# Start-up weight loads: finer first chunk of the `A` weights, reordered SP loads, and the matching PE waits

A Trainium2 kernel in raw Bass, reviewed for correctness before it was run.

## The reference

~~~python
import numpy as np
import jax
import jax.numpy as jnp
def _softmax(x, axis=-1):
    return jax.nn.softmax(x, axis=axis)
def _gelu(x):
    return jax.nn.gelu(x, approximate=True)
def _silu(x):
    return jax.nn.silu(x)
def _sigmoid(x):
    return jax.nn.sigmoid(x)
def _layernorm(x, axis=-1, eps=1e-05):
    m = jnp.mean(x, axis=axis, keepdims=True)
    v = jnp.var(x, axis=axis, keepdims=True)
    return (x - m) / jnp.sqrt(v + eps)
def _scatter_add(tgt, idx, src, axis=0):
    return tgt.at[idx].add(src)
def _segment_sum(src, seg, n):
    return jax.ops.segment_sum(src, seg, n)
kernel_name = 'mk_flamingo_gated_d1_seqx_r4_635fb9'
def setup_inputs(seed: int=0):
    np.random.seed(seed)
    _w = jnp.asarray
    def _rec_inputs():
        import jax
        import jax.numpy as jnp
        _rk = jax.random.key(seed)
        x = -0.0002928 + 1 * jax.random.normal(jax.random.fold_in(_rk, 1), (32, 128, 512), jnp.float32)
        _lenS = 128 - jax.random.randint(jax.random.fold_in(_rk, 7), (32,), 0, max(1, 128 // 4) + 1, jnp.int32)
        _lenS2 = 128 - jax.random.randint(jax.random.fold_in(_rk, 8), (32,), 0, max(1, 128 // 4) + 1, jnp.int32)
        _ctx_512P = jax.random.normal(jax.random.fold_in(_rk, 11), (32, 16, 128), jnp.float32)
        _ctx_512c = jax.random.dirichlet(jax.random.fold_in(_rk, 511), 0.3 * jnp.ones((16,), jnp.float32), (32, 128))
        _ctx_512t = jnp.einsum('bsk,bkd->bsd', _ctx_512c, _ctx_512P)
        _ctx_512t = _ctx_512t * jax.lax.rsqrt(jnp.mean(jnp.square(_ctx_512t)) + 1e-12) * 0.953939
        ctx_512 = 0.000227908 + 0.99994 * (_ctx_512t + 0.3 * jax.random.normal(jax.random.fold_in(_rk, 611), (32, 128, 128), jnp.float32))
        _g = jax.random.normal(jax.random.fold_in(_rk, 9001), (2, 1), jnp.float32)
        _g = jnp.sign(_g) * jnp.maximum(jnp.abs(_g), 1.0) + (_g == 0) * 1.0
        g_xattn = _g[0]
        g_ffn = _g[1]
        return (x, ctx_512, g_xattn, g_ffn)
    x, ctx_512, g_xattn, g_ffn = _rec_inputs()
    def _L0_xattn_setup():
        import jax, jax.numpy as jnp
        import numpy as np
        B, S, L = (2, 256, 256)
        DIM_Q, H, K, D_C, D_CQ, R = (512, 16, 128, 128, 384, 64)
        def _rope_tables(seq_len, dim, dtype):
            inv_freq = 1.0 / 10000.0 ** (jnp.arange(0, dim, 2, dtype=dtype) / dim)
            t = jnp.arange(seq_len, dtype=dtype)
            freqs = t[:, None] * inv_freq[None, :]
            sin = jnp.repeat(jnp.sin(freqs), 2, axis=-1)
            cos = jnp.repeat(jnp.cos(freqs), 2, axis=-1)
            return (sin, cos)
        def _rotate_half(x):
            h = x.shape[-1] // 2
            return jnp.concatenate([-x[..., h:], x[..., :h]], axis=-1)
        key = jax.random.key(seed)
        ks = jax.random.split(key, 8)
        s_in = 1.0 / np.sqrt(DIM_Q)
        s_k = 1.0 / np.sqrt(K)
        s_cq = 1.0 / np.sqrt(D_CQ)
        s_c = 1.0 / np.sqrt(D_C)
        return {'hidden_q': jax.random.normal(ks[0], (B, S, DIM_Q), jnp.float32), 'kv_c': jax.random.normal(ks[1], (B, L, D_C), jnp.float32), 'Wq': jax.random.normal(ks[2], (H * K, DIM_Q), jnp.float32) * s_in, 'w_kc_q': jax.random.normal(ks[3], (H, K, D_CQ), jnp.float32) * s_k, 'w_kc_kv': jax.random.normal(ks[4], (H, K, D_C), jnp.float32) * s_k, 'W_qr': jax.random.normal(ks[5], (H, D_CQ, R), jnp.float32) * s_cq / np.sqrt(R), 'W_kr': jax.random.normal(ks[6], (H, D_C, R), jnp.float32) * s_c, 'Wo': jax.random.normal(ks[7], (DIM_Q, H * K), jnp.float32) * s_k}
    _L0_xattn_all = _L0_xattn_setup()
    _L0_xattn_in = {k: v for k, v in _L0_xattn_all.items() if k in ('Wq', 'w_kc_q', 'w_kc_kv', 'W_qr', 'W_kr', 'Wo')}
    del _L0_xattn_all
    def _L0_ffn_setup():
        import jax, jax.numpy as jnp
        import numpy as np
        B, S, D = (4, 1024, 512)
        E, K, I, J = (8, 2, 352, 1408)
        CAP_FACTOR = 1.25
        STD = 0.02
        def _moe_routed(x_flat, router, w_up_gate, w_down):
            T, d = x_flat.shape
            logits = jnp.einsum('td,de->te', x_flat, router)
            topk_logits, sel = jax.lax.top_k(logits, K)
            cw = jax.nn.softmax(topk_logits, axis=-1).astype(x_flat.dtype)
            C = int(np.ceil(T * K / E * CAP_FACTOR))
            e_flat = sel.reshape(-1)
            oh = jax.nn.one_hot(e_flat, E, dtype=jnp.int32)
            pos_all = jnp.cumsum(oh, axis=0) - oh
            pos = jnp.take_along_axis(pos_all, e_flat[:, None], axis=1)[:, 0]
            valid = pos < C
            safe_pos = jnp.where(valid, pos, C)
            tok = jnp.repeat(jnp.arange(T), K)
            buf = jnp.zeros((E, C, d), x_flat.dtype).at[e_flat, safe_pos].set(x_flat[tok], mode='drop')
            gate_up = jnp.einsum('ecd,edm->ecm', buf, w_up_gate)
            gate, up = jnp.split(gate_up, [I], axis=-1)
            h = jax.nn.silu(gate) * up
            out_buf = jnp.einsum('eci,eid->ecd', h, w_down)
            gathered = out_buf[e_flat, jnp.minimum(safe_pos, C - 1)]
            gathered = gathered * valid[:, None].astype(x_flat.dtype)
            w = cw.reshape(-1)
            y = jnp.zeros((T, d), x_flat.dtype).at[tok].add(w[:, None] * gathered)
            return y
        def _shared_mlp(x_flat, shared_w_up_gate, shared_w_down):
            gu = jnp.einsum('td,dm->tm', x_flat, shared_w_up_gate)
            gate, up = jnp.split(gu, [J], axis=-1)
            return jnp.einsum('tm,md->td', jax.nn.silu(gate) * up, shared_w_down)
        key = jax.random.key(seed)
        kx, kr, ku, kd, ksu, ksd = jax.random.split(key, 6)
        x = jax.random.normal(kx, (B, S, D), dtype=jnp.float32)
        router = STD * jax.random.truncated_normal(kr, -3, 3, (D, E), dtype=jnp.float32)
        w_up_gate = STD * jax.random.truncated_normal(ku, -3, 3, (E, D, 2 * I), dtype=jnp.float32)
        w_down = STD * jax.random.truncated_normal(kd, -3, 3, (E, I, D), dtype=jnp.float32)
        shared_w_up_gate = STD * jax.random.truncated_normal(ksu, -3, 3, (D, 2 * J), dtype=jnp.float32)
        shared_w_down = STD * jax.random.truncated_normal(ksd, -3, 3, (J, D), dtype=jnp.float32)
        return {'x': x, 'router': router, 'w_up_gate': w_up_gate, 'w_down': w_down, 'shared_w_up_gate': shared_w_up_gate, 'shared_w_down': shared_w_down}
    _L0_ffn_all = _L0_ffn_setup()
    _L0_ffn_in = {k: v for k, v in _L0_ffn_all.items() if k in ('router', 'w_up_gate', 'w_down', 'shared_w_up_gate', 'shared_w_down')}
    del _L0_ffn_all
    return {'x': x, 'ctx_512': ctx_512, 'g_xattn': g_xattn, 'g_ffn': g_ffn, 'L0_xattn_Wq': _L0_xattn_in['Wq'], 'L0_xattn_w_kc_q': _L0_xattn_in['w_kc_q'], 'L0_xattn_w_kc_kv': _L0_xattn_in['w_kc_kv'], 'L0_xattn_W_qr': _L0_xattn_in['W_qr'], 'L0_xattn_W_kr': _L0_xattn_in['W_kr'], 'L0_xattn_Wo': _L0_xattn_in['Wo'], 'L0_ffn_router': _L0_ffn_in['router'], 'L0_ffn_w_up_gate': _L0_ffn_in['w_up_gate'], 'L0_ffn_w_down': _L0_ffn_in['w_down'], 'L0_ffn_shared_w_up_gate': _L0_ffn_in['shared_w_up_gate'], 'L0_ffn_shared_w_down': _L0_ffn_in['shared_w_down']}
def reference(x, ctx_512, g_xattn, g_ffn, L0_xattn_Wq, L0_xattn_w_kc_q, L0_xattn_w_kc_kv, L0_xattn_W_qr, L0_xattn_W_kr, L0_xattn_Wo, L0_ffn_router, L0_ffn_w_up_gate, L0_ffn_w_down, L0_ffn_shared_w_up_gate, L0_ffn_shared_w_down):
    import jax
    import jax.numpy as jnp
    def _L0_xattn_ref(hidden_q, kv_c, Wq, w_kc_q, w_kc_kv, W_qr, W_kr, Wo):
        import jax, jax.numpy as jnp
        import numpy as np
        B, S, L = (2, 256, 256)
        DIM_Q, H, K, D_C, D_CQ, R = (512, 16, 128, 128, 384, 64)
        def _rope_tables(seq_len, dim, dtype):
            inv_freq = 1.0 / 10000.0 ** (jnp.arange(0, dim, 2, dtype=dtype) / dim)
            t = jnp.arange(seq_len, dtype=dtype)
            freqs = t[:, None] * inv_freq[None, :]
            sin = jnp.repeat(jnp.sin(freqs), 2, axis=-1)
            cos = jnp.repeat(jnp.cos(freqs), 2, axis=-1)
            return (sin, cos)
        def _rotate_half(x):
            h = x.shape[-1] // 2
            return jnp.concatenate([-x[..., h:], x[..., :h]], axis=-1)
        b, s, _ = hidden_q.shape
        l = kv_c.shape[1]
        q_hk = (hidden_q @ Wq.T).reshape(b, s, H, K)
        q_big = jnp.einsum('bshk,hkq->bshq', q_hk, w_kc_q)
        sin, cos = _rope_tables(l, D_C, kv_c.dtype)
        kv_rope = kv_c * cos[None] + _rotate_half(kv_c) * sin[None]
        q_r = jnp.einsum('bshq,hqr->bhsr', q_big, W_qr)
        k_r = jnp.einsum('bld,hdr->bhlr', kv_rope, W_kr)
        scores = jnp.einsum('bhsr,bhlr->bhsl', q_r, k_r)
        attn = jax.nn.softmax(scores, axis=-1)
        ctx_c = jnp.einsum('bhsl,bld->bhsd', attn, kv_rope)
        ctx_lat = jnp.einsum('bhsd,hkd->bshk', ctx_c, w_kc_kv)
        out = ctx_lat.reshape(b, s, H * K) @ Wo.T
        return out
    def _L0_ffn_ref(x, router, w_up_gate, w_down, shared_w_up_gate, shared_w_down):
        import jax, jax.numpy as jnp
        import numpy as np
        B, S, D = (4, 1024, 512)
        E, K, I, J = (8, 2, 352, 1408)
        CAP_FACTOR = 1.25
        STD = 0.02
        def _moe_routed(x_flat, router, w_up_gate, w_down):
            T, d = x_flat.shape
            logits = jnp.einsum('td,de->te', x_flat, router)
            topk_logits, sel = jax.lax.top_k(logits, K)
            cw = jax.nn.softmax(topk_logits, axis=-1).astype(x_flat.dtype)
            C = int(np.ceil(T * K / E * CAP_FACTOR))
            e_flat = sel.reshape(-1)
            oh = jax.nn.one_hot(e_flat, E, dtype=jnp.int32)
            pos_all = jnp.cumsum(oh, axis=0) - oh
            pos = jnp.take_along_axis(pos_all, e_flat[:, None], axis=1)[:, 0]
            valid = pos < C
            safe_pos = jnp.where(valid, pos, C)
            tok = jnp.repeat(jnp.arange(T), K)
            buf = jnp.zeros((E, C, d), x_flat.dtype).at[e_flat, safe_pos].set(x_flat[tok], mode='drop')
            gate_up = jnp.einsum('ecd,edm->ecm', buf, w_up_gate)
            gate, up = jnp.split(gate_up, [I], axis=-1)
            h = jax.nn.silu(gate) * up
            out_buf = jnp.einsum('eci,eid->ecd', h, w_down)
            gathered = out_buf[e_flat, jnp.minimum(safe_pos, C - 1)]
            gathered = gathered * valid[:, None].astype(x_flat.dtype)
            w = cw.reshape(-1)
            y = jnp.zeros((T, d), x_flat.dtype).at[tok].add(w[:, None] * gathered)
            return y
        def _shared_mlp(x_flat, shared_w_up_gate, shared_w_down):
            gu = jnp.einsum('td,dm->tm', x_flat, shared_w_up_gate)
            gate, up = jnp.split(gu, [J], axis=-1)
            return jnp.einsum('tm,md->td', jax.nn.silu(gate) * up, shared_w_down)
        b, s, d = x.shape
        x_flat = x.reshape(b * s, d)
        routed = _moe_routed(x_flat, router, w_up_gate, w_down)
        shared = _shared_mlp(x_flat, shared_w_up_gate, shared_w_down)
        return (routed + shared).reshape(b, s, d)
    x = x + jnp.tanh(g_xattn[0]) * _L0_xattn_ref(_layernorm(x, axis=-1), ctx_512, L0_xattn_Wq, L0_xattn_w_kc_q, L0_xattn_w_kc_kv, L0_xattn_W_qr, L0_xattn_W_kr, L0_xattn_Wo)
    x = x + jnp.tanh(g_ffn[0]) * _L0_ffn_ref(_layernorm(x, axis=-1), L0_ffn_router, L0_ffn_w_up_gate, L0_ffn_w_down, L0_ffn_shared_w_up_gate, L0_ffn_shared_w_down)
    return x
_drawn_inputs = setup_inputs
def setup_inputs(seed=0):
    import zlib
    import numpy as np
    out = dict(_drawn_inputs(seed))
    spreads = {}
    factors = {'L0_ffn_router': 4.12, 'L0_ffn_w_up_gate': 3.584, 'L0_ffn_w_down': 3.594}
    for name, (base, spread) in spreads.items():
        noise = np.random.default_rng([zlib.crc32(name.encode()), seed]).standard_normal(out[name].shape)
        drawn = base * np.exp(spread * noise) if base else spread * noise
        out[name] = jnp.asarray(drawn.astype(out[name].dtype))
    for name, factor in factors.items():
        out[name] = (out[name] * factor).astype(out[name].dtype)
    return out
~~~

## The kernel before

This version passed the check below.

Parts that the change does not touch are left out, as marked.

~~~python
from contextlib import ExitStack
import concourse.bass as bass
from concourse import mybir
F32 = mybir.dt.float32
BF16 = mybir.dt.bfloat16
I32 = mybir.dt.int32
F16 = mybir.dt.float16
ALU = mybir.AluOpType
ACT = mybir.ActivationFunctionType
AX = mybir.AxisListType
P = 128
NB = 32
S = 128
D = 512
KT = D // P
H = 16
R = 64
DQ = 384
NPAIR = H // 2
UPB = 4
NU = NB * UPB
NG = NB // 2
EPS = 1e-5
RSQRT_SEED = float(0x5F3759DF)
RSQRT_OPS = 11
E = 8
I = 352
CAP = 1280
J = 1408
JT = J // P
SLICE = KT * 2 * P + D
PIECE = SLICE // 2
IT = 3
IW = [P, P, I - 2 * P]
XW = KT * 2 * I + IT * D
XPIECE = XW // 4
TPX = CAP // P
NS = E * TPX
IP = IT * P
TOKEN_MID = NB * S // 2
HI, LO = 0, 1
PASSES = ((HI, HI), (HI, LO), (LO, HI))
FIRST_STEP, LOOP_STEP, LOOPS, LAST_STEP = -24, 16, 5, 135
FFN_FIRST = 98
XS_STEP = 121
SEVEN_FIRST = 33
HALF = 256
M1, M2, M6, M7, M5, M4 = 1, 2, 3, 4, 5, 6
GATE_A, U2, U3, UP_B, U4, GATE_B, UP_A = 1, 2, 3, 4, 5, 6, 7
BODY = 16
def build(nc, x, kv_t, kv_n, gates, Wq, w_qk, W_qr, W_kr, w_kv, Wo_t, router, tables, w_shared, w_expert,
          route_const, token_ids, out):
    ctx = ExitStack()
    with ctx:
        def sem(name):
            return ctx.enter_context(nc.semaphore(name))
        def bank(name):
            return ctx.enter_context(nc.psum_tensor(name, [P, 512], F32))
        ARENA = 53200
        arena = ctx.enter_context(nc.sbuf_tensor("arena", [P, ARENA], F32))
# ... lines 61 to 137 left out
        stage = words(2 * H * (D // 2 + 32))
        wqk_sb = stage[:, 0:3 * H * P].rearrange("p (t h k) -> p t h k", t=3, h=H)
        wqr_sb = stage[:, 3 * H * P:3 * H * (P + R)].rearrange("p (t h r) -> p t h r", t=3, h=H)
        Wq_sb = M_region.rearrange("p (h d) -> p h d", h=H)
        A_w = halves(prob_region[:, 0:H * R]).rearrange("p (l h r) -> p l h r", l=2, h=H)
        Wq_w = [halves(r).rearrange("p (l h d) -> p l h d", l=2, h=H // 2) for r in (k_region[:, 4096:], stage[:, 0:4096])]
# ... lines 144 to 213 left out
        x1_d = nc.dram_tensor("x1_d", [NB, S, D], F32, kind="Internal").ap()
        xn2_d = nc.dram_tensor("xn2_d", [NB * S, 2 * D], BF16, kind="Internal").ap()
        y_d = nc.dram_tensor("y_d", [8, S, D], F32, kind="Internal").ap()
        xrow_d = nc.dram_tensor("xrow_d", [E * CAP, D], F32, kind="Internal").ap()
        const_in, table_in = sem("const_in"), sem("table_in")
        wa_in = [sem(f"wa_in{i}") for i in range(4)]
        wq_in = [sem(f"wq_in{i}") for i in range(4)]
        kr_in = sem("kr_in")
        wo_in = [sem(f"wo_in{i}") for i in range(4)]
# ... lines 223 to 296 left out
        def run_shared(step):
            for v in range(22, 89):
                step(v, None)
        def run_experts(eng, step, first=0, last=NS + 3):
            for k in range(first, 6):
                step(k, None)
            with eng.Fori(0, 3) as it:
                for k in range(6, 6 + 2 * TPX):
                    step(k, it)
            for k in range(6 + 6 * TPX, last):
                step(k, None)
        def attention_over(eng):
            for s, c in ((o_mm, NB), (x1_done, NB), (lg_mm, NB), (lg_up, NB), (xn2_ready, NB), (xn2_lo, NB),
                         (ropeN_step, 6 * NG)):
                eng.wait_ge(s, c)
            for p in range(2):
                for s in (x1_out, xn2_out):
                    eng.wait_ge(s[p], 16 * NB // 2)
        @block.sync
        def _(sp):
            def step(k, it):
                m = k % 8
                u = k + 3
                if within(u, NU):
                    wait(sp, share_lo, u + 1, 16, it)
                    if it is not None:
                        sp.sem_inc(turn_begun, 1)
                    sp.dma_start_transpose(pT[u % 4].rearrange("p l (h n) -> p (l h) n", h=4),
                                           share[u % 2].rearrange("p l n -> p (l n)")).then_inc(pT_in[u % 4], 16)
                if m == 1:
                    g = (k + 23) // 8
                    if within(g, NG):
                        wait(sp, ropeT_step, 5 * g, 10, it)
                        sp.dma_start(kvT_raw, kv_t[at(g, 2, it)]).then_inc(kvt_in, 16)
                if m == 5:
                    g = (k + 11) // 8
                    if within(g, NG):
                        wait(sp, ropeN_step, 6 * g, 12, it)
                        sp.dma_start(kvN_raw, kv_n[at(g, 2, it)]).then_inc(kvn_in, 16)
                if m == 0 and k // 8 - 2 < NG - 1:
                    turn_xn2(2 * (k // 8 - 2) + 1, it)
                if k % 4 == 0 and within(k // 4 - 1, NB):
                    b = k // 4 - 1
                    wait(sp, x1_done, b + 1, 4, it)
                    sp.dma_start(x1_d[at(b, 4, it)], x1[b % 4]).then_inc(x1_out[b % 2], 16)
                if m == 3:
                    g = k // 8 + 2
                    if within(g, NG):
                        for s in range(2):
                            wait(sp, xn1_lo, 2 * g + s + 1, 4, it)
                            if it is not None:
                                sp.sem_inc(turn_begun, 1)
                            sp.dma_start_transpose(
                                xT1[g % 2].rearrange("p l t n -> p (l t) n")[:, :, s * S:(s + 1) * S],
                                xn1_rows[s].rearrange("p l n -> p (l n)")).then_inc(xT1_in[g % 2], 16)
                if m == 4:
                    g = k // 8 + 3
                    if within(g, NG) and g > 0:
                        wait(sp, xn1_lo, 2 * g, 4, it)
                        sp.dma_start(x_ln, x_g[at(g, 2, it)]).then_inc(xln_in, 16)
                if m == 5:
                    g = k // 8 - 1
                    for b in (2 * g + 4, 2 * g + 5):
                        if within(b, NB):
                            wait(sp, x1_out[b % 2], 16 * (b // 2 - 1), 32, it)
                            wait(sp, xn2_ready, b - 3, 4, it)
                            sp.dma_start(x1[b % 4], x[at(b, 4, it)]).then_inc(xres_in[b % 2], 16)
                if m in (6, 7):
                    b = 2 * (k // 8 - 1) + m - 6
                    if within(b, NB):
                        wait(sp, xn2_lo, b + 1, 4, it)
                        sp.dma_start(xn2_b[at(b, 4, it)],
                                     xn2_rows[b % 2][:, 0:2, :].rearrange("p l n -> p (l n)"))\
                            .then_inc(xn2_out[b % 2], 16)
                if m == 6:
                    turn_xn2(2 * (k // 8 - 1), it)
                if -12 <= k < -8:
                    load_m(2 * (k + 12) + 8)
                    load_m(2 * (k + 12) + 9)
                if it is None and (k - FFN_FIRST) % 2 == 1 and within((k - FFN_FIRST + 1) // 2, 12):
                    load_wsh((k - FFN_FIRST + 1) // 2)
            def turn_xn2(b, it):
                if within(b, NB):
                    wait(sp, lg_mm, b if b <= NB - 4 else b - 1, 4, it)
                    if b == NB - 3:
                        sp.wait_ge(ct_mm, NU)
                    if it is not None:
                        sp.sem_inc(turn_begun, 1)
                    sp.dma_start_transpose(xT2(b).rearrange("p l t n -> p (l t) n"),
                                           xn2_rows[b % 2].rearrange("p l n -> p (l n)")).then_inc(xT2_in[b % 2], 16)
            x_g = x.rearrange("(g b) s d -> g s b d", b=2)
            xn2_b = xn2_d.rearrange("(b s) n -> b s n", b=NB)
            xn2_g = xn2_d.rearrange("(g r) n -> g r n", g=8)
            def load_xs(g, it, parts=range(4)):
                for i in parts:
                    sp.dma_start_transpose(xs[g % 2].rearrange("p l t n -> p (l t) n")[:, :, i * S:(i + 1) * S],
                                           xn2_g[at(g, 2, it), i * S:(i + 1) * S]).then_inc(xs_in[g % 2], 16)
            wo_h = Wo_t.rearrange("(h k) n -> h k n", h=H)
            def load_m(h):
                wait(sp, m_mm, h - 3, 0, None)
                sp.dma_start(mf_ring[:, h % 4, 0:D], wo_h[h]).then_inc(wo_in[h % 4], 16)
                sp.dma_start(mf_ring[:, h % 4, D:], w_kv[h]).then_inc(wo_in[h % 4], 16)
            def load_wsh(n):
                sp.wait_ge(m_mm, H)
                wait(sp, wsh_lo, n - 2, 0, None)
                sp.dma_start(wsh_raw[:, n % 3, :], w_shared[n // 2, :, (n % 2) * PIECE:(n % 2 + 1) * PIECE])\
                    .then_inc(wsh_in[n % 3], 16)
            def load_wx(n, it):
                wait(sp, wx_lo, n - 1, 8, it)
                sp.dma_start(wx_raw[:, n % 2, :], w_x[at(n // 4, 2, it), n % 4]).then_inc(wx_in[n % 2], 16)
            w_x = w_expert.rearrange("e p (r n) -> e r p n", r=4)
            w_qk4 = w_qk.rearrange("(t p) (c n) -> c p t n", t=3, c=4)
            W_qr4 = W_qr.rearrange("(t p) (c n) -> c p t n", t=3, c=4)
            def load_a(c):
                heads = slice(4 * c, 4 * c + 4)
                sp.dma_start(wqk_sb[:, :, heads, :].rearrange("p t h k -> p t (h k)"), w_qk4[c]).then_inc(wa_in[c], 16)
                sp.dma_start(wqr_sb[:, :, heads, :].rearrange("p t h r -> p t (h r)"), W_qr4[c]).then_inc(wa_in[c], 16)
            load_a(0)
            sp.dma_start(x_ln, x_g[0]).then_inc(xln_in, 16)
            load_a(1)
            step(-23, None)
            sp.dma_start(table_sb, tables).then_inc(table_in, 16)
            load_a(2)
            load_a(3)
            Wq_h = Wq.rearrange("(h k) d -> k h d", h=H)
            for c in range(4):
                heads = slice(4 * c, 4 * c + 4)
                sp.dma_start(Wq_sb[:, heads, :], Wq_h[:, heads, :]).then_inc(wq_in[c], 16)
            sp.dma_start(kr_stage, W_kr).then_inc(kr_in, 16)
            sp.dma_start(route_sb, route_const).then_inc(const_in, 16)
            sp.dma_start(token_sb, token_ids).then_inc(const_in, 16)
            sp.dma_start(gate_sb, gates).then_inc(const_in, 16)
            sp.dma_start(router_sb, router.rearrange("(t p) e -> p t e", t=KT)).then_inc(const_in, 16)
            for h in range(4):
                load_m(h)
            for k in range(-21, -12):
                step(k, None)
            for h in range(4, 8):
                load_m(h)
            run_steps(sp, step, XS_STEP - 1)
            sp.wait_ge(scored, NU // 2 - 4)
            sp.wait_ge(pr_mm, 8 * NG)
            for p in range(2):
                sp.wait_ge(xn2_out[p], 16 * 2)
            for k in range(XS_STEP, LAST_STEP + 1):
                step(k, None)
                if k < XS_STEP + 4:
                    load_xs(0, None, [k - XS_STEP])
            sp.wait_ge(ct_mm, NU)
            turn_xn2(NB - 1, None)
            for n in range(12, 15):
                load_wsh(n)
            x1_t = x1_d.rearrange("(g b) s d -> g s b d", b=4)
            y_t = y_d.rearrange("(g b) s d -> g s b d", b=4)
            attention_over(sp)
            load_xs(1, None)
            sp.dma_start(y_sb, x1_t[0]).then_inc(y_in, 16)
            for n in range(15, 2 * JT):
                load_wsh(n)
            sp.wait_ge(gu_mm, 11)
            load_xs(2, None)
            for t in range(4):
                sp.wait_ge(y_done, t + 1)
                sp.dma_start(y_d[t], y_sb[:, t, :]).then_inc(y_out, 16)
            sp.wait_ge(y_out, 64)
            sp.dma_start(y_sb, x1_t[1]).then_inc(y_in, 16)
            for r in range(4):
                load_wx(r, None)
            xrow_v = xrow_d.rearrange("(e c p) d -> e c p d", e=E, p=P)
            def expert_step(k, it):
                e = k // TPX + 1
                if k >= 0 and e < E and k % TPX in (0, 2, 4, 6):
                    load_wx(4 * e + k % TPX // 2, it)
                i = k + 2
                if within(i, NS):
                    wait(sp, xg_in[i % 4], 16 * (i // 4 + 1), 80, it)
                    if it is not None:
                        sp.sem_inc(turn_begun, 1)
                    sp.dma_start_transpose(xgT[i % 4].rearrange("p l t n -> p (l t) n"), xg[i % 4])\
                        .then_inc(xgT_in[i % 4], 16)
                i = k - 3
                if within(i, NS):
                    wait(sp, xo_up, i + 1, 20, it)
                    sp.dma_start(xrow_v[at(i // TPX, 2, it), i % TPX], xo[:, i % 4, :]).then_inc(xo_out[i % 4], 16)
                i = k - 1
                if within(i, NS):
                    wait(sp, xhl, i + 1, 20, it)
                    if it is not None:
                        sp.sem_inc(turn_begun, 1)
                    sp.dma_start_transpose(hxT[i % 4].rearrange("p l j n -> p (l j) n"),
                                           h_rows[i % 2].rearrange("p l n -> p (l n)")).then_inc(hxT_in[i % 4], 16)
            for k in range(-2, 1):
                expert_step(k, None)
            for t in range(4):
                sp.wait_ge(y_done, 4 + t + 1)
                sp.dma_start(y_d[4 + t], y_sb[:, t, :]).then_inc(y_out, 16)
            for k in range(1, 6 + 2 * TPX):
                expert_step(k, None)
                if k in (6, 10, 14, 18):
                    load_xs(3, None, [(k - 6) // 4])
                if k == 20:
                    sp.wait_ge(y_out, 16 * 8)
                    sp.dma_start(y_sb, y_t[0]).then_inc(y_in, 16)
            with sp.Fori(0, 2) as it:
                for k in range(6 + 2 * TPX, 6 + 4 * TPX):
                    expert_step(k, it)
            def load_raw(i):
                wait(sp, w_summed, 4 * (i - 1), 0, None)
                sp.dma_start(w_raw[i % 2].rearrange("p j t c n -> p (j t c n)"), w_shared[i, :, 0:KT * 2 * P])\
                    .then_inc(w_raw_in[i % 2], 16)
            sp.wait_ge(wsh_lo, 2 * JT)
            for k in range(6 + 6 * TPX, NS + 3):
                expert_step(k, None)
                if k in (71, 73, 75, 77, 79, 81):
                    load_raw((k - 71) // 2)
            def shared_step(v, it):
                g, m = v // JT, v % JT
                if v in (24, 26, 28, 31, 34):
                    load_raw(6 + (24, 26, 28, 31, 34).index(v))
                if v in (28, 32):
                    sp.wait_ge(y_out, 16 * (12 if v == 28 else 16))
                    sp.dma_start(y_sb, y_t[1] if v == 28 else x1_t[2]).then_inc(y_in, 16)
                if 24 <= v < 32:
                    t = v - 24
                    store_out(t, t, None)
                if v >= 34 and 1 <= m <= 4:
                    t = 4 * (g - 1) + m - 1
                    store_out(t, t, it)
                if v >= 34 and m == 5 and g < 8:
                    wait(sp, y_out, 16 * 4 * (g + 2), 128, it)
                    sp.dma_start(y_sb, x1_t[at(g, 2, it)]).then_inc(y_in, 16)
                if m == (2 if g == 3 else 0) and 3 <= g < 7:
                    wait(sp, gu_mm, 11 * g, 22, it)
# ... lines 530 to 538 left out
                sp.dma_start(out[t], y_sb[:, t % 4, :]).then_inc(y_out, 16)
            sp.wait_ge(y_out, 16 * 40)
        @block.tensor
        def _(pe):
            def step(k, it):
                m = k % 8
                u = k
                if within(u, NU):
                    b, hg = u // 4, u % 4
                    wait(pe, ct_lo, u + 1, 16, it)
                    if hg == 0:
                        wait(pe, x1_done, b - 1, 4, it)
                        if u == 0:
                            pe.wait_ge(m_lo, H)
                    n = 0
                    for h in range(4):
                        for a, w in PASSES:
                            mm = pe.matmul(o_bank[b % 2][:, :], lhsT=cT[u % 2][:, a, h, :], rhs=M_w[:, w, head_of(hg, h), :],
                                           start=(hg == 0 and n == 0), stop=(hg == 3 and n == 11))
                            n += 1
                    if hg == 3:
                        mm.then_inc(o_mm, 1)
                u = k + 2
                if within(u, NU):
                    g, b = u // 8, u // 4
                    wait(pe, pT_in[u % 4], 16 * (u // 4 + 1), 64, it)
                    wait(pe, ct_lo, u - 1, 16, it)
                    if u % 8 == 0:
                        wait(pe, ropeN_step, 6 * (g + 1), 12, it)
                    for n, (a, w) in enumerate(PASSES):
                        mm = pe.matmul(ctx_bank[u % 2][:, :], lhsT=kvN[g % 2][:, a, b % 2, :], rhs=pT[u % 4][:, w, :],
                                       start=(n == 0), stop=(n == 2))
                    mm.then_inc(ct_mm, 1)
                u = k + 6
                if within(u, NU) and u % 2 == 0:
                    g, b, hg = u // 8, u // 4, u % 4
                    wait(pe, exped, u, 16, it)
                    wait(pe, pr_lo, 6 if u == 0 else 8 * g + 2 * hg + 4, 16, it)
                    cols = slice((b % 2) * S, (b % 2 + 1) * S)
                    for i in range(4):
                        mp = 2 * hg + i
                        for n, (a, w) in enumerate(PASSES):
                            for s in range(2):
                                rows = slice(s * R, (s + 1) * R)
                                mm = pe.matmul(score_bank[s][:, i * S:(i + 1) * S], lhsT=qT[g % 2][rows, a, mp, cols],
                                               rhs=kT[g % 2][rows, w, mp, cols], start=(n == 0), stop=(n == 2))
                    mm.then_inc(scored, 1)
                q = k + 12
                if within(q, 8 * NG):
                    g, j = q // 8, q % 8
                    wait(pe, pr_lo, q if q >= 6 else q - 1, 16, it)
                    if q in (0, 1):
                        pe.wait_ge(b_lo, 4 + 4 * q)
                    if q == 1:
                        pe.wait_ge(kr_lo, 1)
                    if j == 0:
                        wait(pe, xT1_in[g % 2], 32 * (g // 2 + 1), 32, it)
                    if j == 1:
                        wait(pe, ropeT_step, 5 * (g + 1), 10, it)
                    for half in range(2):
                        mp = 2 * (j // 2) + half
                        cols = slice(mp * P, (mp + 1) * P)
                        o = piece_bank(q)[:, half * 256:(half + 1) * 256]
                        if j % 2 == 0:
                            for n in range(3 * KT):
                                t, (a, w) = n // 3, PASSES[n % 3]
                                mm = pe.matmul(o, lhsT=B_w[:, a, t, cols], rhs=xT1[g % 2][:, w, t, :],
                                               start=(n == 0), stop=(n == 3 * KT - 1))
                        else:
                            for n, (a, w) in enumerate(PASSES):
                                mm = pe.matmul(o, lhsT=Kr_w[:, a, cols], rhs=kvT[g % 2][:, w, :],
                                               start=(n == 0), stop=(n == 2))
                    mm.then_inc(pr_mm, 1)
                if -12 <= k < -4:
                    fuse_m(2 * (k + 12))
                    fuse_m(2 * (k + 12) + 1)
                misc(k, it)
            def misc(k, it):
                c = k // 8
                if k % 8 in (7, 1):
                    b = 2 * (c - 1) if k % 8 == 7 else 2 * c - 3
                    if within(b, NB - 2):
                        wait(pe, lg_up, b, 4, it)
                        route(b, m_bank, it)
            def route(b, bank, it):
                wait(pe, xT2_in[b % 2], 16 * (b // 2 + 1), 32, it)
                if b == 0:
                    pe.wait_ge(router_split, 5)
                for n in range(3 * KT):
                    mm = pe.matmul(bank[:, 0:3 * E], lhsT=xT2(b)[:, n // KT, n % KT, :],
                                   rhs=router_w[:, n % KT].rearrange("p w e -> p (w e)"),
                                   start=(n == 0), stop=(n == 3 * KT - 1))
                mm.then_inc(lg_mm, 1)
            def fuse_m(h):
                pe.wait_ge(wo_in[h % 4], 32 * (h // 4 + 1))
                if h < 2:
                    pe.wait_ge(b_lo, 5 + h)
                else:
                    pe.wait_ge(m_lo, h - 1)
                pe.matmul(o_bank[h % 2][:, :], lhsT=mf_ring[:, h % 4, D:], rhs=mf_ring[:, h % 4, 0:D],
                          start=True, stop=True).then_inc(m_mm, 1)
            for half in range(2):
                for h in range(8):
                    if h % 4 == 0:
                        pe.wait_ge(wa_in[2 * half + h // 4], 32)
                    for t in range(3):
                        mm = pe.matmul(ab_bank[half][:, h * R:(h + 1) * R], lhsT=wqk_sb[:, t, 8 * half + h, :],
                                       rhs=wqr_sb[:, t, 8 * half + h, :], start=(t == 0), stop=(t == 2))
                mm.then_inc(a_mm, 1)
            pe.wait_ge(table_in, 16)
            for k in range(FIRST_STEP, -12):
                step(k, None)
            for n in range(8):
                half, t = n // KT, n % KT
                if n in (0, 3):
                    pe.wait_ge(a_lo, 1 + n // 3)
                if t == 0:
                    for odd in range(2):
                        pe.wait_ge(wq_lo[odd], 4 * (half + 1))
                if n >= 4:
                    pe.wait_ge(b_lo, n - 3)
                for h in range(8):
                    for i, (a, w) in enumerate(PASSES):
                        mm = pe.matmul(ab_bank[(n + 2) % 4][:, h * R:(h + 1) * R],
                                       lhsT=Wq_w[half][:, a, h, t * P:(t + 1) * P], rhs=A_w[:, w, 8 * half + h, :],
                                       start=(i == 0), stop=(i == 2))
                mm.then_inc(b_mm, 1)
            pe.wait_ge(const_in, 64)
            def gate_up(v, it, parts=(0, 1)):
                g, m = v // JT, v % JT
                wait(pe, h_mul, v - 1, 22, it)
                if m == 0:
                    wait(pe, xs_in[g % 2], 64 * (g // 2 + 1), 64, it)
                if g == 0:
                    pe.wait_ge(wsh_lo, 2 * (m + 1))
                for c in parts:
                    dst = (gate_bank, up_bank)[c][v % 2]
                    for n in range(3 * KT):
                        t, (a, w) = n // 3, PASSES[n % 3]
                        col = t * 2 * P + c * P
                        mm = pe.matmul(dst[:, :], lhsT=wsh[m][:, a, col:col + P], rhs=xs[g % 2][:, w, t, :],
                                       start=(n == 0), stop=(n == 3 * KT - 1))
                if 1 in parts:
                    mm.then_inc(gu_mm, 1)
            def seven(v):
                g, m, n = v // JT, v % JT, v - SEVEN_FIRST
                def x_block(i, j):
                    return xs[g % 2][:, :, 2 * j:2 * j + 2, i * HALF:(i + 1) * HALF]
                def w_block(j, c):
                    return wsh[m][:, :, 0:KT * 2 * P].rearrange("p l (j t c k) -> p l j t c k", j=2, t=2, c=2)[:, :, j, :, c]
                def product(r, xb, wb):
                    for i in range(6):
                        t, (a, w) = i // 3, PASSES[i % 3]
                        mm = pe.matmul(seven_bank(n, r), lhsT=wb[:, a, t, :], rhs=xb[:, w, t, :], start=(i == 0),
                                       stop=(i == 5))
                    return mm
                xc, wc = combined[g % 2], w_seven[m]
                if n == 0:
                    pe.wait_ge(silu_done, v - 1)
                else:
                    pe.wait_ge(half_done, 7 * (n - 1) + U3)
                if m == 0:
                    pe.wait_ge(xs_in[g % 2], 64 * (g // 2 + 1))
                product(0, x_block(0, 0), w_block(0, 0)).then_inc(product_mm, 1)
                if n == 0:
                    pe.wait_ge(h_mul, v - 1)
                else:
                    pe.wait_ge(half_done, 7 * (n - 1) + U4)
                product(1, x_block(0, 1), w_block(1, 0)).then_inc(product_mm, 1)
                if m == 0:
                    pe.wait_ge(x_summed, 2 * (g - 2))
                if g == 3:
                    pe.wait_ge(seven_lo, m + 1)
                if n == 0:
                    pe.wait_ge(silu_done, v)
                else:
                    pe.wait_ge(half_done, 7 * (n - 1) + GATE_B)
                product(2, xc[:, :, 1], wc[:, :, 1]).then_inc(product_mm, 1)
                if n == 0:
                    pe.wait_ge(h_mul, v)
                else:
                    pe.wait_ge(half_done, 7 * (n - 1) + UP_A)
                product(3, xc[:, :, 2], wc[:, :, 2]).then_inc(product_mm, 1)
                pe.wait_ge(m1_up, n + 1)
                product(4, xc[:, :, 0], wc[:, :, 0]).then_inc(product_mm, 1)
                if v < 8 * JT - 1:
                    down(v - 1, None)
                pe.wait_ge(half_done, 7 * n + GATE_A)
                product(5, x_block(1, 1), wc[:, :, 3]).then_inc(product_mm, 1)
                pe.wait_ge(half_done, 7 * n + U2)
                product(6, xc[:, :, 3], w_block(1, 1)).then_inc(gu_mm, 1)
                if v == 8 * JT - 1:
                    down(v - 1, None)
            def down(v, it):
                g, m = v // JT, v % JT
                wait(pe, h_lo, v + 1, 22, it)
                for t in range(4):
                    if m == 0 and v > 0:
                        wait(pe, y_done, 4 * g - 3 + t, 8, it)
                    for n, (a, w) in enumerate(PASSES):
                        mm = pe.matmul(acc_bank[t][:, :], lhsT=hsh[v % 2][:, a, t * P:(t + 1) * P],
                                       rhs=wsh[m][:, w, KT * 2 * P:], start=(m == 0 and n == 0),
                                       stop=(m == JT - 1 and n == 2))
                    if v == 8 * JT - 1:
                        mm.then_inc(acc_mm, 1)
                if m == JT - 1 and v < 8 * JT - 1:
                    mm.then_inc(acc_mm, 1)
            for k in range(-12, NU - 1):
                step(k, None)
            gate_up(0, None)
            step(NU - 1, None)
# ... lines 750 to 833 left out
        def _(act):
# ... lines 835 to 886 left out
            def upper_piece(q, it):
                if within(q, 8 * NG):
                    wait(act, pr_mm, q + 1, 16, it)
                    g, j = q // 8, q % 8
                    jp = slice(2 * (j // 2), 2 * (j // 2) + 2)
                    dst = (qT, kT)[j % 2][g % 2]
                    if q == 9:
# ... lines 894 to 900 left out
            def split_wx(n, it):
# ... lines 902 to 905 left out
                act.copy(wx[e % 2][:, HI, r * XPIECE:(r + 1) * XPIECE], wx_raw[:, n % 2, :]).then_inc(wx_hi, 1)
            def upper_a(half):
                act.wait_ge(a_mm, half + 1)
                act.copy(A_w[:, HI, 8 * half:8 * half + 8, :].rearrange("p h r -> p (h r)"),
                         ab_bank[half][:, :]).then_inc(a_hi, 1)
            def upper_wq(h):
                if h % 4 == 0:
                    act.wait_ge(wq_in[h // 4], 16)
                act.copy(Wq_w[h // 8][:, HI, h % 8, :], Wq_sb[:, h, :]).then_inc(wq_hi, 1)
            def upper_b(n):
                act.wait_ge(b_mm, n + 1)
# ... lines 917 to 1005 left out
        def _(dve):
            def lower(dst, src, hi):
                return dve.tensor_tensor(dst, src, hi, ALU.subtract)
            def step(k, it):
# ... lines 1010 to 1052 left out
                if within(q, 8 * NG):
                    wait(dve, pr_hi, q + 1, 16, it)
                    g, j = q // 8, q % 8
                    jp = slice(2 * (j // 2), 2 * (j // 2) + 2)
                    dst = (qT, kT)[j % 2][g % 2]
                    lower(dst[:, LO, jp, :], piece_bank(q)[:, :].rearrange("p (m n) -> p m n", m=2),
# ... lines 1059 to 1095 left out
            def rsqrt_link(i, g2, g1, it):
                has2, has1 = within(g2, NG), within(g1, NG)
                cols = slice(0 if has2 else 2, 4 if has1 else 2)
                v, y, n = var_eps[:, cols], rstd[:, cols], newton[:, cols]
                if i == 1:
# ... lines 1101 to 1134 left out
            def norm_2(s, g2, g1, it):
                if within(g2, NG):
# ... lines 1137 to 1139 left out
                    dve.tensor_scalar(xn2[:, s, :], x1[b % 4], mean_var[:, s, 0:1], rstd[:, s:s + 1],
                                      ALU.subtract, ALU.mult).then_inc(xn2_ready, 1)
            def lower_a(half):
                dve.wait_ge(a_hi, half + 1)
                lower(A_w[:, LO, 8 * half:8 * half + 8, :].rearrange("p h r -> p (h r)"), ab_bank[half][:, :],
                      A_w[:, HI, 8 * half:8 * half + 8, :].rearrange("p h r -> p (h r)")).then_inc(a_lo, 1)
            def lower_wq(h):
                dve.wait_ge(wq_hi, h + 1)
                lower(Wq_w[h // 8][:, LO, h % 8, :], Wq_sb[:, h, :], Wq_w[h // 8][:, HI, h % 8, :])\
                    .then_inc(wq_lo[0], 1)
            def lower_b(n):
                dve.wait_ge(b_hi, n + 1)
                cols = slice((n // KT) * 512, (n // KT + 1) * 512)
                lower(B_w[:, LO, n % KT, cols], ab_bank[(n + 2) % 4][:, :], B_w[:, HI, n % KT, cols]).then_inc(b_lo, 1)
            for k in range(FIRST_STEP, -14):
# ... lines 1155 to 1265 left out
            def low_hot(r):
                c, rows = r // 2, slice(r % 2 * 16, r % 2 * 16 + 16)
                dve.tensor_tensor(low_is[:, c, rows, :], ramp_up[:, 0:P].unsqueeze(1).broadcast_to([P, 16, P]),
                                  slot_low[:, c, rows].unsqueeze(2).broadcast_to([P, 16, P]),
                                  ALU.is_equal).then_inc(onehots, 1)
            def high_hot(r):
                c, rows = r // 2, slice(r % 2 * 16, r % 2 * 16 + 16)
                link(dve.tensor_tensor(high_is[:, c, rows, :],
                                       ramp_up[:, 0:NS].unsqueeze(1).broadcast_to([P, 16, NS]),
# ... lines 1275 to 1283 left out
            def lower_wsh(n):
                dve.wait_ge(wsh_hi, n + 1)
                cols = slice((n % 2) * PIECE, (n % 2 + 1) * PIECE)
                lower(wsh[n // 2][:, LO, cols], wsh_raw[:, n % 3, :], wsh[n // 2][:, HI, cols]).then_inc(wsh_lo, 1)
            attention_over(dve)
# ... lines 1289 to 1398 left out
        def _(pool):
# ... lines 1400 to 1459 left out
            def lower_wsh(n):
                pool.wait_ge(wsh_hi, n + 1)
                cols = slice((n % 2) * PIECE, (n % 2 + 1) * PIECE)
                pool.tensor_tensor(wsh[n // 2][:, LO, cols], wsh_raw[:, n % 3, :], wsh[n // 2][:, HI, cols],
                                   ALU.subtract).then_inc(wsh_lo, 1)
# ... lines 1465 to 1469 left out
            for h in range(1, H, 2):
                pool.wait_ge(wq_hi, h + 1)
                pool.tensor_tensor(Wq_w[h // 8][:, LO, h % 8, :], Wq_sb[:, h, :], Wq_w[h // 8][:, HI, h % 8, :],
                                   ALU.subtract).then_inc(wq_lo[1], 1)
            pool.wait_ge(const_in, 64)
# ... lines 1475 to 1480 left out
            def lower_wx(n, it):
                e, cols = n // 4, slice((n % 4) * XPIECE, (n % 4 + 1) * XPIECE)
                wait(pool, wx_hi, n + 1, 8, it)
                pool.tensor_tensor(wx[e % 2][:, LO, cols], wx_raw[:, n % 2, :], wx[e % 2][:, HI, cols],
# ... lines 1485 to 1565 left out
def kernel(**inputs):
# ... lines 1567 to 1585 left out
    arrays = {
# ... lines 1587 to 1589 left out
        "gates": np.ascontiguousarray(np.broadcast_to(np.concatenate([f["g_xattn"], f["g_ffn"]]), (P, 2))),
        "Wq": f["L0_xattn_Wq"],
        "w_qk": np.ascontiguousarray(f["L0_xattn_w_kc_q"].transpose(2, 0, 1).reshape(DQ, H * P)),
        "W_qr": np.ascontiguousarray(f["L0_xattn_W_qr"].transpose(1, 0, 2).reshape(DQ, H * R)),
# ... lines 1594 to 1605 left out
    args = [nc.dram_tensor(k, a.shape, mybir.dt.from_np(a.dtype), kind="ExternalInput").ap()
            for k, a in arrays.items()]
    out = nc.dram_tensor("result", (NB, S, D), F32, kind="ExternalOutput").ap()
# ... lines 1609 to 1612 left out
~~~

## The change

The change lets TensorE start the fused `w_qk`·`W_qr` products sooner. It loads head 0 of the first weight chunk on its own, so the first product waits for two small transfers instead of four heads of data. The remaining three heads follow, and PE waits for them before head 1. `A` chunks 2 and 3 and the first `Wq` chunk move ahead of the rope inputs and tables, so weights arrive in the order the preamble uses them.

~~~diff
--- before.py
+++ after.py
@@ -406,23 +406,29 @@
                 sp.dma_start(wx_raw[:, n % 2, :], w_x[at(n // 4, 2, it), n % 4]).then_inc(wx_in[n % 2], 16)
             w_x = w_expert.rearrange("e p (r n) -> e r p n", r=4)
             w_qk4 = w_qk.rearrange("(t p) (c n) -> c p t n", t=3, c=4)
             W_qr4 = W_qr.rearrange("(t p) (c n) -> c p t n", t=3, c=4)
-            def load_a(c):
+            def load_a(c, first=0, n=4):
+                heads = slice(4 * c + first, 4 * c + first + n)
+                sp.dma_start(wqk_sb[:, :, heads, :].rearrange("p t h k -> p t (h k)"),
+                             w_qk4[c][:, :, first * P:(first + n) * P]).then_inc(wa_in[c], 16)
+                sp.dma_start(wqr_sb[:, :, heads, :].rearrange("p t h r -> p t (h r)"),
+                             W_qr4[c][:, :, first * R:(first + n) * R]).then_inc(wa_in[c], 16)
+            def load_wq(c):
                 heads = slice(4 * c, 4 * c + 4)
-                sp.dma_start(wqk_sb[:, :, heads, :].rearrange("p t h k -> p t (h k)"), w_qk4[c]).then_inc(wa_in[c], 16)
-                sp.dma_start(wqr_sb[:, :, heads, :].rearrange("p t h r -> p t (h r)"), W_qr4[c]).then_inc(wa_in[c], 16)
-            load_a(0)
+                sp.dma_start(Wq_sb[:, heads, :], Wq_h[:, heads, :]).then_inc(wq_in[c], 16)
+            Wq_h = Wq.rearrange("(h k) d -> k h d", h=H)
+            load_a(0, 0, 1)
+            load_a(0, 1, 3)
+            load_a(1)
             sp.dma_start(x_ln, x_g[0]).then_inc(xln_in, 16)
-            load_a(1)
+            load_a(2)
+            load_a(3)
+            load_wq(0)
             step(-23, None)
             sp.dma_start(table_sb, tables).then_inc(table_in, 16)
-            load_a(2)
-            load_a(3)
-            Wq_h = Wq.rearrange("(h k) d -> k h d", h=H)
-            for c in range(4):
-                heads = slice(4 * c, 4 * c + 4)
-                sp.dma_start(Wq_sb[:, heads, :], Wq_h[:, heads, :]).then_inc(wq_in[c], 16)
+            for c in range(1, 4):
+                load_wq(c)
             sp.dma_start(kr_stage, W_kr).then_inc(kr_in, 16)
             sp.dma_start(route_sb, route_const).then_inc(const_in, 16)
             sp.dma_start(token_sb, token_ids).then_inc(const_in, 16)
             sp.dma_start(gate_sb, gates).then_inc(const_in, 16)
@@ -640,8 +646,10 @@
             for half in range(2):
                 for h in range(8):
                     if h % 4 == 0:
                         pe.wait_ge(wa_in[2 * half + h // 4], 32)
+                    if half == 0 and h == 1:
+                        pe.wait_ge(wa_in[0], 64)
                     for t in range(3):
                         mm = pe.matmul(ab_bank[half][:, h * R:(h + 1) * R], lhsT=wqk_sb[:, t, 8 * half + h, :],
                                        rhs=wqr_sb[:, t, 8 * half + h, :], start=(t == 0), stop=(t == 2))
                 mm.then_inc(a_mm, 1)
~~~

## The check

The check is the build for the chip, then a run in the instruction-level simulator with its race detector on. The run must end, and the outputs must be finite and agree with the reference within bounds. The ways it can end:

A. it passes
B. a data race: two accesses to the same memory (SBUF, PSUM or DRAM) that nothing orders, a PSUM bank conflict among them
C. a semaphore race: a wait that different increments can meet, or an increment or clear that is not ordered with a wait and can change what the wait sees
D. deadlock or hang: instructions wait on each other for ever, whether the build finds the cycle, the simulator stops, or the run times out
E. NaN or inf turns up in an output or on the way
F. wrong values: finite, but they differ from the reference by more than the check allows
G. a read of memory that was never written or still holds another tile's data, or an access out of bounds
H. the build refuses the kernel: no space, an operand or instruction that the hardware rules do not allow, or a check of the builder such as low-precision accumulation
I. the chip stops the program with an error

## The review, before the run

**Slices and layouts.** `load_a(c, first, n)` writes heads `4c+first` to `4c+first+n`. The source is `w_qk4[c][:, :, first * P:(first + n) * P]`. Each chunk of `w_qk4` is 512 columns, or four heads of 128. Each chunk of `W_qr4` is 256 columns, or four heads of 64. Calls `(0, 0, 1)` and `(0, 1, 3)` cover heads 0 and 1–3 exactly once. The defaults reproduce the old transfer. Merging `(h k)` stays contiguous, including for a single head. Safe.

**Reordering on SP.** The moved transfers carry no wait in either version. `step(-23, None)` issues only the first `kvT_raw` load, whose threshold is zero. `Wq_h` is now defined before `load_wq` first runs. `Wq_sb` lies in `M_region`, apart from `stage`, and its load was already unguarded, so issuing it earlier adds no conflict in the visible code. `xln_in`, `kvt_in`, `table_in` and `wq_in[c]` keep their totals. No deadlock: nothing on SP waits here, and every PE threshold is reachable.

**PSUM.** `ab_bank[0]` is written by the same matmuls in the same order with the same flags. The extra PE wait falls between complete head groups. Numerics are unchanged.

**Counts on `wa_in`.** `wa_in[1]` to `wa_in[3]` each get two transfers of 16 and a wait for 32, which is the whole total. That wait proves both operands landed.

`wa_in[0]` now gets four transfers:
- `wqk` head 0, +16
- `wqr` head 0, +16
- `wqk` heads 1–3, +16
- `wqr` heads 1–3, +16

The total is 64. PE first runs `pe.wait_ge(wa_in[2 * half + h // 4], 32)` for head 0, then the added `pe.wait_ge(wa_in[0], 64)` before head 1. The second wait is exact. The first takes half of what may be in flight.

SP issues all four with no wait between them, so nothing orders the last two to start after the first two finish. The Trainium skill, in "DMA: Bandwidth & Descriptors", says a transfer's 16 counts come from engines that finish independently. It also says that two transfers in flight on one semaphore can meet a threshold before the earlier one has landed.

Here eight engines could each finish all four transfers, giving 8 × 4 = 32, while the other eight have not delivered head 0. Counting only whole completions, the third and fourth transfers would also make 32. PE may then read `wqk_sb[:, t, 0, :]` or `wqr_sb[:, t, 0, :]` while they are being written. Issue order on one queue does not order completion.

The old code avoided this: one semaphore per chunk, always awaited at its full total. Most of the file does the same. `wo_in[h % 4]`, `wsh_in[n % 3]` and `wx_in[n % 2]` refill a slot only after its previous load was consumed. `const_in` is awaited at 64 by PE.

**Evidence the other way.** The SP wait on `x1_out[b % 2]` looks similar. At step 8c+5 it asks for 16c on the even semaphore, while the store issued at 8c+4 makes c+1 issued. That version passed, so the detector may credit same-queue transfers in order. That case differs: the two stores are eight steps apart, and the protected access is another transfer on the same queue. In the change, four transfers start back to back and a different engine consumes the data.

**Least trusted place.** The wait for 32 on `wa_in[0]` before head 0. A separate semaphore for the head-0 pair, awaited at 32, would remove the ambiguity. The race detector should object at this wait. If it does not, in-order completion in the simulator would give correct values.

Chances: A 27%, B 9%, C 59%, D 1%, E 0.5%, F 1%, G 1%, H 1%, I 0.5%.

Forecast: C

## The result

The version failed with a semaphore race.

~~~text
SemaphoreRace: PE (I-1537) waits for semaphore $102 wa_in0 >= 32, which can be met by SP (I-52) (incremented it to 16), SP (I-53) (incremented it to 32) and also by SP (I-54) (incremented it to 48), SP (I-55) (incremented it to 64): on hardware the wait may pass after either.
~~~

## The repair

A later version passed the same check. Against the failing version:

~~~diff
--- before.py
+++ after.py
@@ -210,18 +210,19 @@
         acc_bank = [o_bank[0], o_bank[1], t_bank, c_bank]
         gate_bank = [score_bank[0], p_bank]
         up_bank = [score_bank[1], m_bank]
         xd_bank = [o_bank[0], o_bank[1]]
         x1_d = nc.dram_tensor("x1_d", [NB, S, D], F32, kind="Internal").ap()
         xn2_d = nc.dram_tensor("xn2_d", [NB * S, 2 * D], BF16, kind="Internal").ap()
         y_d = nc.dram_tensor("y_d", [8, S, D], F32, kind="Internal").ap()
         xrow_d = nc.dram_tensor("xrow_d", [E * CAP, D], F32, kind="Internal").ap()
         const_in, table_in = sem("const_in"), sem("table_in")
+        wa_first = sem("wa_first")
         wa_in = [sem(f"wa_in{i}") for i in range(4)]
         wq_in = [sem(f"wq_in{i}") for i in range(4)]
         kr_in = sem("kr_in")
         wo_in = [sem(f"wo_in{i}") for i in range(4)]
         a_mm, a_hi, a_lo, b_mm, b_hi, b_lo = sem("a_mm"), sem("a_hi"), sem("a_lo"), sem("b_mm"), sem("b_hi"), sem("b_lo")
         kr_hi, kr_lo = sem("kr_hi"), sem("kr_lo")
         wq_hi, wq_lo = sem("wq_hi"), [sem("wq_lo_even"), sem("wq_lo_odd")]
         m_mm, m_hi, m_lo = sem("m_mm"), sem("m_hi"), sem("m_lo")
         tanh_done = sem("tanh_done")
@@ -404,21 +405,21 @@
             def load_wx(n, it):
                 wait(sp, wx_lo, n - 1, 8, it)
                 sp.dma_start(wx_raw[:, n % 2, :], w_x[at(n // 4, 2, it), n % 4]).then_inc(wx_in[n % 2], 16)
             w_x = w_expert.rearrange("e p (r n) -> e r p n", r=4)
             w_qk4 = w_qk.rearrange("(t p) (c n) -> c p t n", t=3, c=4)
             W_qr4 = W_qr.rearrange("(t p) (c n) -> c p t n", t=3, c=4)
             def load_a(c, first=0, n=4):
                 heads = slice(4 * c + first, 4 * c + first + n)
                 sp.dma_start(wqk_sb[:, :, heads, :].rearrange("p t h k -> p t (h k)"),
-                             w_qk4[c][:, :, first * P:(first + n) * P]).then_inc(wa_in[c], 16)
+                             w_qk4[c][:, :, first * P:(first + n) * P]).then_inc(wa_first if n == 1 else wa_in[c], 16)
                 sp.dma_start(wqr_sb[:, :, heads, :].rearrange("p t h r -> p t (h r)"),
-                             W_qr4[c][:, :, first * R:(first + n) * R]).then_inc(wa_in[c], 16)
+                             W_qr4[c][:, :, first * R:(first + n) * R]).then_inc(wa_first if n == 1 else wa_in[c], 16)
             def load_wq(c):
                 heads = slice(4 * c, 4 * c + 4)
                 sp.dma_start(Wq_sb[:, heads, :], Wq_h[:, heads, :]).then_inc(wq_in[c], 16)
             Wq_h = Wq.rearrange("(h k) d -> k h d", h=H)
             load_a(0, 0, 1)
             load_a(0, 1, 3)
             load_a(1)
             sp.dma_start(x_ln, x_g[0]).then_inc(xln_in, 16)
             load_a(2)
@@ -639,22 +640,22 @@
                 pe.wait_ge(wo_in[h % 4], 32 * (h // 4 + 1))
                 if h < 2:
                     pe.wait_ge(b_lo, 5 + h)
                 else:
                     pe.wait_ge(m_lo, h - 1)
                 pe.matmul(o_bank[h % 2][:, :], lhsT=mf_ring[:, h % 4, D:], rhs=mf_ring[:, h % 4, 0:D],
                           start=True, stop=True).then_inc(m_mm, 1)
             for half in range(2):
                 for h in range(8):
-                    if h % 4 == 0:
+                    if half == 0 and h == 0:
+                        pe.wait_ge(wa_first, 32)
+                    elif h % 4 == 0 or (half == 0 and h == 1):
                         pe.wait_ge(wa_in[2 * half + h // 4], 32)
-                    if half == 0 and h == 1:
-                        pe.wait_ge(wa_in[0], 64)
                     for t in range(3):
                         mm = pe.matmul(ab_bank[half][:, h * R:(h + 1) * R], lhsT=wqk_sb[:, t, 8 * half + h, :],
                                        rhs=wqr_sb[:, t, 8 * half + h, :], start=(t == 0), stop=(t == 2))
                 mm.then_inc(a_mm, 1)
             pe.wait_ge(table_in, 16)
             for k in range(FIRST_STEP, -12):
                 step(k, None)
             for n in range(8):
                 half, t = n // KT, n % KT
~~~

## Which parts matter

Each of these was run through the same check:

- only the part of the repair at lines 219 to 219 (from `wa_in = [sem(f"wa_in{i}") for i in range(4)]`) of the failing version: failed with a semaphore race, as before
- the repair without its part at lines 413 to 415 (from `w_qk4[c][:, :, first * P:(first + n) * P]).then_inc(wa_in[c], 16)`) of the failing version: deadlocked ("DeadlockException: Deadlock detected! / simulate(): machine quiescent with 72 timeline(s) still parked — deadlock: /   core 0 I-14744: parked on SemWait { wait: SyncWait { sync_type: semaphore, id: 116, ant_name: Some("a_mm"), wait_mode: sem_ge_imm, wait_value: Some(1), wait_reg: None }, receive_overhead_ns: 8 }")
- the repair without its part at lines 648 to 651 (from `if h % 4 == 0:`) of the failing version: deadlocked ("DeadlockException: Deadlock detected! / simulate(): machine quiescent with 72 timeline(s) still parked — deadlock: /   core 0 I-14744: parked on SemWait { wait: SyncWait { sync_type: semaphore, id: 116, ant_name: Some("a_mm"), wait_mode: sem_ge_imm, wait_value: Some(1), wait_reg: None }, receive_overhead_ns: 8 }")

## Why

The fault is that head 0's wait asks for only part of the count that may be in flight on its semaphore. After the change `load_a(0, 0, 1)` and `load_a(0, 1, 3)` each start two transfers, and all four end in `.then_inc(wa_in[c], 16)` with `c` equal to 0. SP places no wait between them, so `wa_in[0]` can rise to 4 × 16 = 64.

PE reaches `pe.wait_ge(wa_in[2 * half + h // 4], 32)` at `half` 0, `h` 0. It then multiplies `wqk_sb[:, t, 0, :]` by `wqr_sb[:, t, 0, :]`. The wait is meant to prove that the two head-0 transfers have landed, but any 32 of the 64 counts meet it.

The tool's message is this sum. Only these two calls raise `wa_in[0]`. Counted in issue order, I-52 and I-53 are the `wqk` and `wqr` transfers of head 0, at 16 and 32. I-54 and I-55 are those of heads 1–3, at 48 and 64. The checker says the wait "can be met by" the first pair "and also by" the second, so passing it does not show which pair finished.

The Trainium skill, "DMA: Bandwidth & Descriptors", gives the mechanism. A transfer's 16 counts come from DMA engines that finish independently, and a later transfer's early counts can fill in for an earlier transfer's missing ones. Eight engines done with all four transfers give 8 × 4 = 32 while the other eight may still owe head-0 data.

The added `pe.wait_ge(wa_in[0], 64)` before head 1 is exact, because 64 is the whole total. It comes too late to protect head 0. The waits on `wa_in[1]` to `wa_in[3]` are also exact: two transfers each, awaited at 32.

The repair has three parts that work together:
- `wa_first = sem("wa_first")` creates a separate semaphore.
- `.then_inc(wa_first if n == 1 else wa_in[c], 16)` moves the head-0 pair onto it. Only `load_a(0, 0, 1)` has `n == 1`.
- PE waits for `wa_first` at 32 before head 0, and for `wa_in[0]` at 32 before head 1.

Both semaphores now total 32 and are awaited at 32. This is a cure: each wait proves exactly the transfers whose data is read next.

The runs of parts agree. The declaration alone failed with the same race, since nothing uses it.

Without the increments part, PE's first wait is for `wa_first` at 32, and nothing increments it.

Without the waits part, head 0's old wait is met by the heads 1–3 pair, since `wa_in[0]` now totals 32. PE then stops at `pe.wait_ge(wa_in[0], 64)` before head 1.

In both deadlocks PE's stuck wait comes before `mm.then_inc(a_mm, 1)` in its own code order. A consumer such as `upper_a(0)` first runs `act.wait_ge(a_mm, half + 1)`, that is, `a_mm >= 1`. The consumer therefore waits for PE, and PE waits for counts that never come. The message names `a_mm` and the value 1, but not the engine that is parked.

The slicing in `load_a`, the new order of loads and `load_wq` are kept unchanged in the passing version, so they did not cause the failure.

The runs do not show whether this simulator's data would have been wrong. They also do not show why the checker accepts the wait on `x1_out[b % 2]`, which the review found to ask for 16c while c+1 stores are issued. Awaiting 64 before head 0 should also remove the ambiguity but would lose the early start; that is not run.

## On a chip

It could do harm on a chip: PE could pass the wait while some engines still owe head-0 weights, and the products in `ab_bank[0]` would then use stale or unwritten SBUF. This rests on the Trainium skill page "DMA: Bandwidth & Descriptors", which reports stale reads on trn2 when two transfers in flight shared a semaphore; no chip run of this kernel is shown.

## The review in hindsight

The review was right. The step that decided it was setting the total against the threshold: "The total is 64", then "The second wait is exact. The first takes half of what may be in flight." It backed this with 8 × 4 = 32 and proposed "A separate semaphore for the head-0 pair, awaited at 32", which is the core of the repair that passed. The repair also lowers the wait on `wa_in[0]` before head 1 from 64 to 32, which the review did not mention.

One supporting sentence matches the pairs in the checker's message but is weak as an account of the chip: "Counting only whole completions, the third and fourth transfers would also make 32." All four transfers have 128 partitions as the outer dimension on both sides, so by the skill's rule each should use all 16 engines. By the same skill, an engine's semaphore write lands only after every earlier write from that engine. Complete third and fourth transfers would then imply that the first two had landed. The hazard comes from engines at different stages, which the sentence before it had already described.

The comparison with `x1_out[b % 2]` was a fair reason to leave some chance for a pass. The two grounds given for the difference, eight steps apart and a same-queue consumer, hold in the code, but nothing shows that the checker goes by them.

## What to carry to other kernels

When a load is split so that a consumer can start earlier, add up every increment that can have been issued on its semaphore by the time the wait passes, earlier ones included, and compare the sum with each wait. A wait below that sum may not say which transfers landed, even when one queue issued them in order. Give each separately awaited group its own semaphore and wait for its full total. Change the increments and the waits together, since either one without the other deadlocked here.
